# Token-id column of the first feed-forward pass's dispatch rows moved from Pool to ScalarE, with new waits in `place` and wider spacing of the shared-expert units

A Trainium2 kernel in raw Bass, reviewed for correctness before it was run.

## The reference

~~~python
import numpy as np
import jax
import jax.numpy as jnp
def _softmax(x, axis=-1):
    return jax.nn.softmax(x, axis=axis)
def _gelu(x):
    return jax.nn.gelu(x, approximate=True)
def _silu(x):
    return jax.nn.silu(x)
def _sigmoid(x):
    return jax.nn.sigmoid(x)
def _layernorm(x, axis=-1, eps=1e-05):
    m = jnp.mean(x, axis=axis, keepdims=True)
    v = jnp.var(x, axis=axis, keepdims=True)
    return (x - m) / jnp.sqrt(v + eps)
def _scatter_add(tgt, idx, src, axis=0):
    return tgt.at[idx].add(src)
def _segment_sum(src, seg, n):
    return jax.ops.segment_sum(src, seg, n)
kernel_name = 'mk_macaron_d1_jaxref_r8_869317'
def setup_inputs(seed: int=0):
    np.random.seed(seed)
    _w = jnp.asarray
    def _L0_attn_setup():
        import math
        import jax, jax.numpy as jnp
        import numpy as np
        B, L, HID = (2, 256, 256)
        H = 16
        D = HID // H
        EPS = 1e-06
        ROPE_BASE = 10000.0
        BETA_MIN, BETA_MAX = (0.8, 0.9995)
        def _rope_cache(seq_len, dim):
            half = dim // 2
            inv_freq = 1.0 / ROPE_BASE ** (jnp.arange(half, dtype=jnp.float32) / float(half))
            t = jnp.arange(seq_len, dtype=jnp.float32)
            freqs = t[:, None] * inv_freq[None, :]
            return (jnp.cos(freqs), jnp.sin(freqs))
        def _apply_rope(x, cos, sin):
            half = x.shape[-1] // 2
            xe, xo = (x[..., :half], x[..., half:])
            c = cos[None, None]
            s = sin[None, None]
            return jnp.concatenate([xe * c - xo * s, xe * s + xo * c], axis=-1)
        def _deltanet(x, Wq, Wk, Wv, Wg, bg, Wo, bo):
            Bb, Ll, _ = x.shape
            split = lambda t: t.reshape(Bb, Ll, H, D).transpose(0, 2, 1, 3)
            q = split(x @ Wq)
            k = split(x @ Wk)
            v = split(x @ Wv)
            cos, sin = _rope_cache(Ll, D)
            q = _apply_rope(q, cos, sin)
            k = _apply_rope(k, cos, sin)
            beta = jax.nn.sigmoid(x @ Wg + bg)
            beta = jnp.clip(beta, BETA_MIN, BETA_MAX).transpose(0, 2, 1)
            phi_q = jax.nn.elu(q) + 1.0
            phi_k = jax.nn.elu(k) + 1.0
            pq = phi_q.transpose(2, 0, 1, 3)
            pk = phi_k.transpose(2, 0, 1, 3)
            vt = v.transpose(2, 0, 1, 3)
            bt = beta.transpose(2, 0, 1)
            S0 = jnp.zeros((Bb, H, D, D), jnp.float32)
            z0 = jnp.zeros((Bb, H, D), jnp.float32)
            def step(carry, inp):
                S, z = carry
                pq_t, pk_t, v_t, b_t = inp
                S = S * b_t[..., None, None] + pk_t[..., :, None] * v_t[..., None, :]
                z = z * b_t[..., None] + pk_t
                numer = jnp.einsum('bhd,bhde->bhe', pq_t, S)
                denom = jnp.sum(pq_t * z, axis=-1, keepdims=True) + EPS
                return ((S, z), numer / denom)
            (_, _), y = jax.lax.scan(step, (S0, z0), (pq, pk, vt, bt))
            y = y.transpose(1, 0, 2, 3).reshape(Bb, Ll, HID)
            return y @ Wo + bo
        key = jax.random.key(seed)
        ks = jax.random.split(key, 6)
        sc = 1.0 / math.sqrt(HID)
        return {'x': jax.random.normal(ks[0], (B, L, HID), jnp.float32), 'Wq': jax.random.normal(ks[1], (HID, HID), jnp.float32) * sc, 'Wk': jax.random.normal(ks[2], (HID, HID), jnp.float32) * sc, 'Wv': jax.random.normal(ks[3], (HID, HID), jnp.float32) * sc, 'Wg': jax.random.normal(ks[4], (HID, H), jnp.float32) * sc, 'bg': jnp.full((H,), math.log(0.98 / (1.0 - 0.98)), jnp.float32), 'Wo': jax.random.normal(ks[5], (HID, HID), jnp.float32) * sc, 'bo': jnp.zeros((HID,), jnp.float32)}
    _L0_attn_in = _L0_attn_setup()
    def _L0_ffn_setup():
        import jax, jax.numpy as jnp
        import numpy as np
        B, L, D = (2, 128, 256)
        E, K = (8, 2)
        H, HS = (176, 352)
        key = jax.random.key(seed)
        ks = jax.random.split(key, 9)
        s = 0.02
        return {'x': jax.random.normal(ks[0], (B, L, D), dtype=jnp.float32), 'gate_w': jax.random.normal(ks[1], (E, D), dtype=jnp.float32) * s, 'w_gate': jax.random.normal(ks[2], (E, D, H), dtype=jnp.float32) * s, 'w_up': jax.random.normal(ks[3], (E, D, H), dtype=jnp.float32) * s, 'w_down': jax.random.normal(ks[4], (E, H, D), dtype=jnp.float32) * s, 'shgate_w': jax.random.normal(ks[5], (D,), dtype=jnp.float32) * s, 'shw_gate': jax.random.normal(ks[6], (D, HS), dtype=jnp.float32) * s, 'shw_up': jax.random.normal(ks[7], (D, HS), dtype=jnp.float32) * s, 'shw_down': jax.random.normal(ks[8], (HS, D), dtype=jnp.float32) * s}
    _L0_ffn_in = _L0_ffn_setup()
    _d = {'L0_attn_x': _L0_attn_in['x'], 'L0_attn_Wq': _L0_attn_in['Wq'], 'L0_attn_Wk': _L0_attn_in['Wk'], 'L0_attn_Wv': _L0_attn_in['Wv'], 'L0_attn_Wg': _L0_attn_in['Wg'], 'L0_attn_bg': _L0_attn_in['bg'], 'L0_attn_Wo': _L0_attn_in['Wo'], 'L0_attn_bo': _L0_attn_in['bo'], 'L0_ffn_gate_w': _L0_ffn_in['gate_w'], 'L0_ffn_w_gate': _L0_ffn_in['w_gate'], 'L0_ffn_w_up': _L0_ffn_in['w_up'], 'L0_ffn_w_down': _L0_ffn_in['w_down'], 'L0_ffn_shgate_w': _L0_ffn_in['shgate_w'], 'L0_ffn_shw_gate': _L0_ffn_in['shw_gate'], 'L0_ffn_shw_up': _L0_ffn_in['shw_up'], 'L0_ffn_shw_down': _L0_ffn_in['shw_down']}
    _x0 = _d['L0_attn_x']
    _d['L0_attn_x'] = jax.random.normal(jax.random.fold_in(jax.random.key(seed), 1), (4, 1024, 256), dtype=_x0.dtype)
    del _x0
    return _d
def reference(L0_attn_x, L0_attn_Wq, L0_attn_Wk, L0_attn_Wv, L0_attn_Wg, L0_attn_bg, L0_attn_Wo, L0_attn_bo, L0_ffn_gate_w, L0_ffn_w_gate, L0_ffn_w_up, L0_ffn_w_down, L0_ffn_shgate_w, L0_ffn_shw_gate, L0_ffn_shw_up, L0_ffn_shw_down):
    def _L0_attn_ref(x, Wq, Wk, Wv, Wg, bg, Wo, bo):
        import math
        import jax, jax.numpy as jnp
        import numpy as np
        B, L, HID = (2, 256, 256)
        H = 16
        D = HID // H
        EPS = 1e-06
        ROPE_BASE = 10000.0
        BETA_MIN, BETA_MAX = (0.8, 0.9995)
        def _rope_cache(seq_len, dim):
            half = dim // 2
            inv_freq = 1.0 / ROPE_BASE ** (jnp.arange(half, dtype=jnp.float32) / float(half))
            t = jnp.arange(seq_len, dtype=jnp.float32)
            freqs = t[:, None] * inv_freq[None, :]
            return (jnp.cos(freqs), jnp.sin(freqs))
        def _apply_rope(x, cos, sin):
            half = x.shape[-1] // 2
            xe, xo = (x[..., :half], x[..., half:])
            c = cos[None, None]
            s = sin[None, None]
            return jnp.concatenate([xe * c - xo * s, xe * s + xo * c], axis=-1)
        def _deltanet(x, Wq, Wk, Wv, Wg, bg, Wo, bo):
            Bb, Ll, _ = x.shape
            split = lambda t: t.reshape(Bb, Ll, H, D).transpose(0, 2, 1, 3)
            q = split(x @ Wq)
            k = split(x @ Wk)
            v = split(x @ Wv)
            cos, sin = _rope_cache(Ll, D)
            q = _apply_rope(q, cos, sin)
            k = _apply_rope(k, cos, sin)
            beta = jax.nn.sigmoid(x @ Wg + bg)
            beta = jnp.clip(beta, BETA_MIN, BETA_MAX).transpose(0, 2, 1)
            phi_q = jax.nn.elu(q) + 1.0
            phi_k = jax.nn.elu(k) + 1.0
            pq = phi_q.transpose(2, 0, 1, 3)
            pk = phi_k.transpose(2, 0, 1, 3)
            vt = v.transpose(2, 0, 1, 3)
            bt = beta.transpose(2, 0, 1)
            S0 = jnp.zeros((Bb, H, D, D), jnp.float32)
            z0 = jnp.zeros((Bb, H, D), jnp.float32)
            def step(carry, inp):
                S, z = carry
                pq_t, pk_t, v_t, b_t = inp
                S = S * b_t[..., None, None] + pk_t[..., :, None] * v_t[..., None, :]
                z = z * b_t[..., None] + pk_t
                numer = jnp.einsum('bhd,bhde->bhe', pq_t, S)
                denom = jnp.sum(pq_t * z, axis=-1, keepdims=True) + EPS
                return ((S, z), numer / denom)
            (_, _), y = jax.lax.scan(step, (S0, z0), (pq, pk, vt, bt))
            y = y.transpose(1, 0, 2, 3).reshape(Bb, Ll, HID)
            return y @ Wo + bo
        return _deltanet(x, Wq, Wk, Wv, Wg, bg, Wo, bo)
    def _L0_ffn_ref(x, gate_w, w_gate, w_up, w_down, shgate_w, shw_gate, shw_up, shw_down):
        import jax, jax.numpy as jnp
        import numpy as np
        B, L, D = (2, 128, 256)
        E, K = (8, 2)
        H, HS = (176, 352)
        b, l, d = x.shape
        xf = x.reshape(-1, d)
        logits = jnp.einsum('td,ed->te', xf.astype(jnp.float32), gate_w)
        probs = jax.nn.softmax(logits.astype(jnp.float32), axis=-1)
        weights, indices = jax.lax.top_k(probs, K)
        weights = (weights / weights.sum(-1, keepdims=True)).astype(x.dtype)
        onehot = jax.nn.one_hot(indices, E, dtype=x.dtype)
        combine = jnp.einsum('tk,tke->te', weights, onehot)
        g = jnp.einsum('td,edh->teh', xf, w_gate)
        u = jnp.einsum('td,edh->teh', xf, w_up)
        h = jax.nn.silu(g) * u
        out = jnp.einsum('teh,ehd,te->td', h.astype(jnp.float32), w_down.astype(jnp.float32), combine.astype(jnp.float32))
        sgate = jax.nn.sigmoid(xf @ shgate_w)[:, None]
        sh = jax.nn.silu(xf @ shw_gate) * (xf @ shw_up) @ shw_down
        out = out + (sgate * sh).astype(jnp.float32)
        return out.astype(x.dtype).reshape(b, l, d)
    x = L0_attn_x
    x = x + 0.5 * _L0_ffn_ref(_layernorm(x, axis=-1), L0_ffn_gate_w, L0_ffn_w_gate, L0_ffn_w_up, L0_ffn_w_down, L0_ffn_shgate_w, L0_ffn_shw_gate, L0_ffn_shw_up, L0_ffn_shw_down)
    x = x + _L0_attn_ref(_layernorm(x, axis=-1), L0_attn_Wq, L0_attn_Wk, L0_attn_Wv, L0_attn_Wg, L0_attn_bg, L0_attn_Wo, L0_attn_bo)
    x = x + 0.5 * _L0_ffn_ref(_layernorm(x, axis=-1), L0_ffn_gate_w, L0_ffn_w_gate, L0_ffn_w_up, L0_ffn_w_down, L0_ffn_shgate_w, L0_ffn_shw_gate, L0_ffn_shw_up, L0_ffn_shw_down)
    return x
_drawn_inputs = setup_inputs
def setup_inputs(seed=0):
    import zlib
    import numpy as np
    out = dict(_drawn_inputs(seed))
    spreads = {'L0_attn_bg': (3.891820192337036, 0.2), 'L0_attn_bo': (0.0, 0.1)}
    factors = {'L0_attn_Wq': 3.128,
     'L0_attn_Wg': 2.952,
     'L0_ffn_gate_w': 6.897,
     'L0_ffn_w_gate': 6.031,
     'L0_ffn_w_up': 5.977,
     'L0_ffn_w_down': 5.959,
     'L0_ffn_shgate_w': 8.0,
     'L0_ffn_shw_gate': 5.836,
     'L0_ffn_shw_up': 5.763,
     'L0_ffn_shw_down': 5.757}
    for name, (base, spread) in spreads.items():
        noise = np.random.default_rng([zlib.crc32(name.encode()), seed]).standard_normal(out[name].shape)
        drawn = base * np.exp(spread * noise) if base else spread * noise
        out[name] = jnp.asarray(drawn.astype(out[name].dtype))
    for name, factor in factors.items():
        out[name] = (out[name] * factor).astype(out[name].dtype)
    return out
~~~

## The kernel before

This version passed the check below.

Parts that the change does not touch are left out, as marked.

~~~python
import concourse.bass as bass
from concourse import mybir
from collections import namedtuple
from contextlib import ExitStack
import numpy as np
F32 = mybir.dt.float32
F32R = mybir.dt.float32r
U32 = mybir.dt.uint32
I32 = mybir.dt.int32
BF16 = mybir.dt.bfloat16
ALU = mybir.AluOpType
ACT = mybir.ActivationFunctionType
AX = mybir.AxisListType
B, L, D = 4, 1024, 256
HEADS, DH = 16, 16
E, HE, HS = 8, 176, 352
P = 128
KD = D // P
GT = 4
GN = GT * P
NT = B * L // P
NG = NT // GT
CB = L // P
NR = E + 2
VW = DH + 2
QKV = 3 * D
CG = 32
LN_EPS, DEN_EPS = 1e-5, 1e-6
BETA_MIN, BETA_MAX = 0.8, 0.9995
SLOTS = 2 * NT + E - 1
ROWS = B * L + P
XW = D + 3
YROWS = 2 * B * L + 2 * P * SLOTS
HALF = GN // 2
HJ = (P, P, HS - 2 * P)
REST = HE - P
DUP = 64
ROUND = 12582912.0
C_ID = 0
C_IOTA = C_ID + P
C_HALF = C_IOTA + SLOTS + 1
C_RESET = C_HALF + GT
C_BASE = C_RESET + E * (GT + 1)
C_FIRST = C_BASE + E
C_CAUSAL = C_FIRST
C_ONES = C_CAUSAL + P
C_BLOCK = C_ONES + P
C_ROPE = C_BLOCK + 2 * VW
C_PAR = C_ROPE + CB * 16
C_TOK = C_PAR + 2
C_OWN = C_TOK + NT
C_EXP = C_OWN + GT
C_ROW = C_EXP + 2 * P
C_ALL = C_ROW + E
# ... lines 55 to 93 left out
RINGS = {"feed": dict(T=(0, 1, 2), GU=(3, 4, 5), PY=(6, 7)),
         "experts": dict(T=(0, 1, 2, 3, 4), G=(5, 6, 7)),
         "attend": dict(QK=(5,), V=(6,), T=(7,), O=(4,), W=(0,), D=(1,), B=(2,), R=(3,), GU=(1,), PY=(6,))}
EARLY = (("l", 31), ("e", 32), ("l", 32), ("e", 33), ("l", 33))
AHEAD = 2
LAG = 2
SLOT_OF = ((0, 1, 2, 3, 4, 0, 1, 2), (0, 2, 1, 3, 0, 2, 1, 4))
A_SLOT = (0, 2)
XN_OF = {"F": (0, 1, 2, 4, 5), "A": (0,), "R": (3, 1)}
SUMS_FIRST = (5, 6, 7)
WP_AT = (10, 20)
XGD, YSD = 6, 4
FILL = {-12: 2, -11: 1, -9: 2, -7: 2, -6: 1, -5: 2, -4: 2}
def getr(table, key):
    return table.setdefault(key, [])
class Plan:
# ... lines 110 to 187 left out
    def rows(self, f):
        each = [(c, k) for c in range(GT) for k in range(2)]
        return [[x] for x in each] if f == 0 else [each[i:i + 2] for i in range(0, len(each), 2)]
    def downs(self, f, g, x):
        if self.phase == "attend":
            return 0
        return self.units - len(self.pending) + ((1 if g > 0 else -1) if f == 0 else (2 * x[0] + x[1]) * 2 // 3)
    def shared(self, f, g):
        return [lambda hf=hf, j=j: self.unit(f, g, hf, j) for hf in range(2) for j in range(3)]
    def unit(self, f, g, hf, j):
        m = self.units
        self.units += 1
        self.take(("gu", f, g, hf, j), "GU")
        self.add("gate_up", f, g, SLOT_OF[f][g], hf, j, m)
# ... lines 202 to 215 left out
    def flow(self, f, done):
        steps = []
        for g in range(NG):
            todo = list(zip((-6, 3, 5, 9, 9.5, 14, 16.5, 17, 17.5, 21.5, 23.5, *(25 + 1.25 * i for i in range(2 * GT))), self.before(f, g) + self.route(f, g)))
            if g == 1:
# ... lines 221 to 240 left out
    def experts(self, f):
        self.phase = "experts"
        self.units_by[f] = self.units
        self.add("expert_start", f)
        for j in range(XGD):
# ... lines 246 to 256 left out
                self.take(("y", f, j - 2))
                self.add("expert_down", f, j - 2)
            if f == 1 and j == 4:
                self.end_back[0][0]()
            if f == 0 and j in WP_AT:
                self.add("split", NP - KD + WP_AT.index(j))
            if j + 2 < SLOTS:
                self.xg(f, j + 2)
            if j + XGD < SLOTS:
                self.add("fetch", f, j + XGD)
    def xg(self, f, j):
        self.take(("xg", f, j))
        self.add("expert_x", f, j)
    def stage(self):
        def prepare(k):
            self.add("split", k)
            if k + 2 < NP:
                self.add("load", k + 2)
                self.add("rows", k + 2)
        self.add("load", 0)
        self.add("load", 1)
        self.add("rows", 0)
        self.add("rows", 1)
        units = [s for g in range(6) for s in self.shared(0, g)]
        head = 31
        self.weave(self.flow(0, {}), [(2.9, lambda: prepare(0)), (8, lambda: prepare(1)), (8.5, lambda: self.add("gates"))],
                   [(14 + 4.9 * (k - 2), lambda k=k: prepare(k)) for k in range(2, NP - KD)],
                   [(12.5 + 2.9 * u, s) for u, s in enumerate(units[:head])])
        self.table(0, units[head:])
        self.experts(0)
        self.phase = "feed"
        self.attention(self.shared(0, 7) + self.shared(0, 6))
        self.phase = "feed"
        units = [s for g in range(NG) for s in self.shared(1, g)]
        head = 21
        todo = [list(zip(at, steps)) for at, steps in self.end]
        self.weave(*todo, [(13.8, lambda: self.count(1)), (16, lambda: self.slots(1, 1)), (18.2, lambda: self.slots(1, 2))], [(.2 + 2.2 * u, s) for u, s in enumerate(units[len(EARLY):head])])
        self.flush()
        self.experts(1)
        self.phase = "feed"
        rest = units[head:]
        for k, s in zip((3, 7), self.end_back[1]):
            rest.insert(k, s)
        ready_now = [g for g in range(NG) if 6 * (g + 1) <= head]
        for groups in (SUMS_FIRST, ready_now, [g for g in range(NG) if g not in ready_now and g not in SUMS_FIRST]):
            for k in range(2):
                for g in groups:
                    self.add("sum", 1, g, k)
        for g in (*ready_now, SUMS_FIRST[0], *(g for g in range(NG) if g not in ready_now and g not in SUMS_FIRST), *SUMS_FIRST[1:]):
            for hf in range(2):
                self.add("store", g, hf)
        for s in rest:
            s()
        self.flush()
    def attention(self, fill):
# ... lines 312 to 317 left out
        for i in range(NT):
            put(early, i - 11, lambda i=i: (i < GT and self.add("combine", i), self.add("tile_sum", i // GT, i % GT)))
            put(late, i - 11, lambda i=i: self.add("tile_mean", i // GT, i % GT))
            put(early, i - 10, lambda i=i: self.add("tile_variance", i // GT, i % GT))
        for g in range(NG):
            r = []
            first = 4 * g
# ... lines 325 to 333 left out
            put(early, first - 2, lambda g=g: self.add("beta_decay", g))
            put(begin if g < NG - 1 else late, first - 1 - g // (NG - 1), lambda g=g: self.add("decay_copy", g))
        for g in range(1, NG):
            put(late, 4 * g - 16, lambda g=g: self.add("sum", 0, g, 0))
            put(late, 4 * g - 14, lambda g=g: self.add("sum", 0, g, 1))
# ... lines 339 to 342 left out
        for i in range(NT):
            put(late, i + 2, lambda i=i: self.add("row_mean", i // GT, i % GT))
            put(end, i + 2, lambda i=i: self.add("row_variance", i // GT, i % GT))
        for g in range(NG - 1):
            t, steps = 4 * g, self.later(g)
            where = ((early, 6), (end, 6), (early, 7), (early, 8), (early, 8), (early, 9), (late, 9), (early, 10), (late, 10), (early, 11), (late, 11),
                     (late, 11), (late, 12), (late, 13 if g < NG - 4 else 12), (late, 14 if g < NG - 4 else 13))
            if g == NG - 2:
                where = ((late, 5), (end, 5), (early, 6), (late, 6), (late, 6), (early, 7), (late, 7), (late, 7), (early, 8), (late, 8), (end, 8))
            for (w, k), s in zip(where, steps):
                put(w, t + k, s)
        for (w, k), s in zip(EARLY, self.shared(1, 0)):
            put({"e": early, "l": late}[w], k, s)
        again = [self.again(g) for g in range(NG)]
        for (w, k), s in zip(((late, 26), (late, 28)), again[0]):
            put(w, k, s)
        for (w, k), s in zip(((end, 29), (late, 31)), again[1]):
            put(w, k, s)
        self.end = [((0, 2.1, 2.2, 2.3), self.later(NG - 2)[11:]), ((-1, 2, 2.05, 6.7, 6.8, 9, 10, 10.1, 10.5, 13.5, 13.7, 14, 14.1, 14.2, 14.3), self.later(NG - 1))]
        self.end += [(at, again[g]) for g, at in ((2, (1, 5)), (3, (1.2, 12)), (4, (5, 24)), (7, (14,)), (5, (17.5, 30)))]
        self.end_back = again[6][:1], again[6][1:] + again[7][1:]
# ... lines 364 to 442 left out
NP = 2 + E + E + KD
# ... lines 444 to 447 left out
def build(nc, x_d, wq_d, wk_d, wv_d, wg_d, bg_d, wo_d, bo_d, gw_d, eg_d, eu_d, ed_d, sgw_d, sg_d, su_d, sd_d, c_d, pad_d, xs_d, y_d, xt_d, out_d):
# ... lines 449 to 451 left out
    with ctx:
        def sb(name, shape, dt=F32):
            return ctx.enter_context(nc.sbuf_tensor(name, shape, dt))
        def sem(name):
            return ctx.enter_context(nc.semaphore(name))
        X = sb("X", [P, NT, D])
        CN = sb("CN", [P, C_ALL])
        SGU = [sb(f"SGU{k}", [P, 2, KD, HS], F32R) for k in "hl"]
        SD = sb("SD", [P, 3, D])
        EGU = [sb(f"EGU{k}", [P, E, KD, 2 * HE], F32R) for k in "hl"]
        ED = [sb(f"ED{k}", [P, E, D], F32R) for k in "hl"]
        ER = sb("ER", [P, E, D], F32R)
        with nc.sbuf_tensor("SHARED", [P, 2 * KD * QKV], F32) as SHARED:
            pass
        WP = [sb(f"WP{k}", [P, KD, QKV], F32R) for k in "hl"]
        WO = sb("WO", [P, KD, D])
        WR = sb("WR", [P, KD, CG])
        WG = sb("WG", [P, KD, CG])
        BO = sb("BO", [P, D])
        HBG = sb("HBG", [P, 1])
        ST = sb("ST", [P, GT, 6])
        MV = sb("MV", [P, GT, 2])
        SUMA = sb("SUMA", [P, GT])
        NMA = sb("NMA", [P, 2, GT])
        VARA = sb("VARA", [P, 2, GT])
        VE = sb("VE", [P, 2, GT])
        NM = sb("NM", [P, 2, GT])
        RS = sb("RS", [P, GT])
        NB = sb("NB", [P, GT])
        SUMR = sb("SUMR", [P, GT])
        NMR = sb("NMR", [P, 2, GT])
        VARR = sb("VARR", [P, 2, GT])
        RSR = sb("RSR", [P, NT])
        NBR = sb("NBR", [P, NT])
        LG = sb("LG", [P, GT, NR])
        TOP = sb("TOP", [P, GT, 8])
        IDX = sb("IDX", [P, GT, 8], U32)
        TOPI = sb("TOPI", [P, 2, GT])
        GAP = sb("GAP", [P, GT])
        SGC = sb("SGC", [P, NT])
        POSU = sb("POSU", [P, 2, NT], U32)
        POS = sb("POS", [P, 2, GT])
        EID = sb("EID", [1, SLOTS], I32)
        ROWI = sb("ROWI", [1, SLOTS], I32)
        PADI = sb("PADI", [1, E], I32)
        EIDB = sb("EIDB", [P, SLOTS])
        OFFS = sb("OFFS", [P, SLOTS])
        SECOND = sb("SECOND", [P, 2])
        DEST = sb("DEST", [P, SLOTS], U32)
        SLOTW = 2 * KD * GN
        ZN = 5 * SLOTW
        ZH = ZN + 3 * GT * XW
        ZT = ZH + 1408
        ZR = ZT + 1472
        ZS = ZR + 464
        SIZE = ZS + 2 * QKV
        with nc.sbuf_tensor("MEMR", [P, SIZE], F32R) as MEMR:
            pass
        MEM = sb("MEM", [P, SIZE])
# ... lines 511 to 519 left out
        XT = [[part(KD * GN, F32R).rearrange("p (k n) -> p k n", k=KD) for _ in range(2)] for _ in range(5)]
        XTP = [MEM[:, (2 * k + 1) * KD * GN:(2 * k + 2) * KD * GN] for k in range(5)]
        part = zone(ZN, ZH)
        XN = [part(GT * XW).rearrange("p (c d) -> p c d", c=GT) for _ in range(3)]
        part = zone(ZH, ZT)
        HU = [part(HALF) for _ in range(3)]
        TH = [part(HALF) for _ in range(2)]
        part = zone(ZS, SIZE)
        STG = [part(QKV) for _ in range(2)]
        part = zone(ZT, ZR)
        CMPE = part(SLOTS * (E - 1)).rearrange("p (j e) -> p j e", e=E - 1)
        CNT, TILES, CUM, SHIFT = (part(E) for _ in range(4))
        DIFF = part(E - 1)
        LINE = part(SLOTS)[0:1]
        UNUSED = part(SLOTS)
        part = zone(ZT, ZR)
        XTF = part(KD * GN).rearrange("p (k n) -> p k n", k=KD)
        part = zone(ZR, ZS)
        HOT = part(2 * GT * E).rearrange("p (k t e) -> p k t e", k=2, e=E)
        TMP = part(2 * GT * E).rearrange("p (k t e) -> p k t e", k=2, e=E)
        MEMB, RUN = (part(E * (GT + 1)).rearrange("p (e t) -> p e t", e=E) for _ in range(2))
        LT = part(P)
        SQR = part(D // 2).bitcast(BF16)
        part = zone(ZN, ZR)
        XG = [part(XW) for _ in range(XGD)]
        YS = [part(D) for _ in range(YSD)]
        TE = [part(HE) for _ in range(2)]
        H = [part(2 * P) for _ in range(2)]
        WT = part(SLOTS)
        XGR, HTR = ([[part(D, F32R).rearrange("p (k t) -> p k t", k=2) for _ in range(2)] for _ in range(2)] for _ in range(2))
        part = zone(3 * SLOTW, ZN)
        RC, RT = part(2 * D), part(2 * D)
        QK = [part(2 * D) for _ in range(2)]
        VA = [part(HEADS * VW).rearrange("p (h d) -> p h d", d=VW) for _ in range(3)]
        YG = [part(2 * D).rearrange("p (k d) -> p k d", k=2) for _ in range(2)]
# ... lines 555 to 558 left out
        SQ = part(D // 2).bitcast(BF16)
        part = zone(ZT, ZR)
        QT, KT = ([part(2 * P).rearrange("p (a t) -> p a t", a=2) for _ in range(2)] for _ in range(2))
        BT, DP = part(P), part(P)
        EN = part(GT)
        IDEC = [part(GT * HEADS).rearrange("p (c h) -> p c h", c=GT) for _ in range(2)]
        PT = [part(2 * GT).rearrange("p (a c) -> p a c", a=2) for _ in range(2)]
        DN, RD = part(HEADS), part(HEADS)
        part = zone(ZH - GT * XW, ZH)
        QM = [part(4 * P).rearrange("p (a o t) -> p a o t", a=2, o=2) for _ in range(2)]
        part = zone(ZS, SIZE)
        OS = part(4 * P)
        XTR = part(KD * GN).rearrange("p (k n) -> p k n", k=KD)
        SQ0 = XTR[:, 0, 0:D // 2].bitcast(BF16)
        part = zone(SLOTW, 2 * SLOTW)
        AM = [part(8 * P).rearrange("p (b i t) -> p b i t", b=2, i=4) for _ in range(2)]
        part = zone(ZH, ZT)
        U = [part(4 * VW).rearrange("p (a n) -> p a n", a=2) for _ in range(2)]
        DS = part(4 * VW).rearrange("p (a n) -> p a n", a=2)
        Y = part(D).rearrange("p (h d) -> p h d", d=DH)
        YT = part(D).rearrange("p (k t) -> p k t", k=KD)
        HU = (HU, [SHARED[:, k * HALF:(k + 1) * HALF] for k in range(3)])
        TH = (TH, [SHARED[:, (3 + k) * HALF:(4 + k) * HALF] for k in range(2)])
        part = zone(ZT - D // 2, ZT)
        SQS = part(D // 2).bitcast(BF16)
        PSA = ctx.enter_context(nc.psum_tensor("PSA", [P, 8 * 512], F32))
        PS = [PSA[:, k * 512:(k + 1) * 512] for k in range(8)]
        SCORES = PSA[:, 0:4 * 512].rearrange("p (b i t) -> p b i t", b=4, i=4)
# ... lines 587 to 705 left out
        def _(sp):
            for c in range(GT):
                sp.dma_start(X[:, c:c + 1, :], xt_view[:, c:c + 1, :]).then_inc(s_first[c], 16)
            sp.dma_start(CN[:, 0:C_FIRST], c_d[:, 0:C_FIRST]).then_inc(s_const, 16)
            def load(k):
                if k >= 2:
# ... lines 712 to 720 left out
            def rows(k):
                g = k + 1
                if g < NG:
                    sp.dma_start(X[:, g * GT:(g + 1) * GT, :], xt_view[:, g * GT:(g + 1) * GT, :]).then_inc(s_x[g], 16)
                if k == 0:
# ... lines 726 to 729 left out
                if k == 1:
                    sp.dma_start(CN[:, C_FIRST:C_ALL], c_d[:, C_FIRST:C_ALL]).then_inc(s_tables, 16)
                if k == NP - 1:
                    sp.dma_start(BO[:, :], bo_d.rearrange("(a n) -> a n", a=1).broadcast_to([P, D])).then_inc(s_bo, 16)
                    sp.dma_start(WO[:, :, :], wo_d.rearrange("(k p) n -> p k n", p=P)).then_inc(s_wo, 16)
            def slots(f, part):
# ... lines 736 to 738 left out
                _, ends = nc.values_load_multi_w_load_instructions(PADI[0:1, 0:E], engines=[mybir.EngineType.SP], min_val=0, max_val=E * ROWS - P,
                                                                   skip_runtime_bounds_check_because="rows that were counted")
                for e, row in enumerate(ends):
                    sp.dma_start(xs_d[bass.ds(row, P), :].rearrange("(a b) d -> a (b d)", a=16), pad_d[e].rearrange("(a b) d -> a (b d)", a=16)).then_inc(s_padw, 16)
            def fetch(f, j):
                if j == 0:
                    for k in range(len(XN)):
                        for h in range(2):
                            if stored(f_end(f), k) > 0:
# ... lines 748 to 776 left out
            def store(g, hf):
                if g in SUMS_FIRST:
                    taken(sp, ("py", 1, g, hf))
                else:
                    sp.wait_ge(s_sum[1][g], sums(1, g))
                tiles = slice(g * GT + 2 * hf, g * GT + 2 * hf + 2)
                sp.dma_start(ot_view[:, tiles, :], X[:, tiles, :]).then_inc(s_store, 16)
            run(plan, {"load": load, "rows": rows, "slots": slots, "fetch": fetch, "collect": collect, "turned_store": turned_store, "turned_back": turned_back, "store": store})
            sp.wait_ge(s_store, 32 * NG)
        @block.gpsimd
        def _(pool):
            pool.wait_ge(s_prep, 3)
# ... lines 789 to 798 left out
            def stats(r):
# ... lines 800 to 805 left out
                elif n.kind == "A":
                    pool.wait_ge(s_asq, GT * (n.g + 1))
                    var, mean = VARA[:, h, :], NMA[:, h, :]
                else:
                    pool.wait_ge(s_var, r + 1)
                if n.kind != "R":
                    prev = [i for i in range(r) if norms[i].kind in "FA"]
                    if prev:
                        pool.wait_ge(s_xn, prev[-1] + 1)
                if n.kind != "F":
                    if figures(r) > 0:
                        pool.wait_ge(s_rstd, figures(r))
                    nc.gpsimd.tensor_scalar(NM[:, h, :], mean, 16.0, None, ALU.mult)
                    nc.gpsimd.tensor_scalar(VE[:, h, :], var, LN_EPS, None, ALU.add).then_inc(s_eps, 1)
                    pool.wait_ge(s_eps, figures(r) - NG + 1)
                nc.gpsimd.tensor_tensor(rs, VE[:, h, :], CN[:, C_HALF:C_HALF + GT], ALU.pow).then_inc(s_pow, 1)
                pool.wait_ge(s_pow, figures(r) + 1)
                nc.gpsimd.tensor_tensor(nb, NM[:, h, :], rs, ALU.mult).then_inc(s_rstd, 1)
            def bias(i):
                if i == 0:
                    pool.wait_ge(s_bo, 16)
                if i % GT == 0:
                    pool.wait_ge(s_xn, norm_a[i // GT] + 1)
                nc.gpsimd.tensor_tensor(X[:, i, :], X[:, i, :], BO[:, :], ALU.add).then_inc(s_boa, 1)
            def place(r):
                n = norms[r]
                q = n.f * NG + n.g
                pool.wait_ge(s_e2, q + 1)
                nc.gpsimd.tensor_copy(XN[n.xn][:, :, D], CN[:, C_TOK + n.g * GT:C_TOK + (n.g + 1) * GT]).then_inc(s_row, 1)
                pool.wait_ge(s_row, q + 1)
                pool.wait_ge(s_pos, q + 1)
            def scatter(r, c, k, downs):
                n = norms[r]
                i = n.g * GT + c
                if downs > 0:
                    pool.wait_ge(s_dn, downs)
                pool.indirect_dma_start(out=xs_d, out_offset=bass.IndirectOffsetOnAxis(ap=POSU[:, k, i:i + 1], axis=0),
                                        in_=XN[n.xn][:, c, :], in_offset=None).then_inc(s_sct[n.xn][c // 2], 16)
            def expert_start(f):
                for k in range(len(XN)):
                    for h in range(2):
                        if stored(f_end(f), k) > 0:
                            pool.wait_ge(s_sct[k][h], stored(f_end(f), k))
                pool.wait_ge(s_dn, plan.units_by[f])
                for k in range(2):
                    h = nc.gpsimd.memset(H[k][:, :], 0.0)
                h.then_inc(s_pads, 1)
            def expert_down(f, j):
                taken(pool, ("y", f, j))
                pool.wait_ge(s_dest, f * SLOTS + j + 1)
                pool.indirect_dma_start(out=y_d[f], out_offset=bass.IndirectOffsetOnAxis(ap=DEST[:, j:j + 1], axis=0),
                                        in_=YS[j % YSD], in_offset=None).then_inc(s_ys[j % YSD], 16)
            def sum_(f, g, k):
                if k == 0 and g == (1, SUMS_FIRST[0])[f]:
                    for q in range(YSD):
                        pool.wait_ge(s_ys[q], y_stores(f, q))
                if k == 0 and not (f == 1 and g in SUMS_FIRST):
# ... lines 863 to 868 left out
            def attend_start():
                for k in range(3):
                    h = nc.gpsimd.memset(VA[k][:, :, :], 1.0)
                h.then_inc(s_start, 1)
            def proj(n):
                taken(pool, ("qk", n))
                nc.gpsimd.tensor_tensor(RC, RC, RT, ALU.add).then_inc(s_ro, 1)
            def scale_v(n):
                va = VA[n % 3]
# ... lines 878 to 880 left out
                pool.wait_ge(s_vc, n + 1)
                nc.gpsimd.tensor_tensor(va[:, :, 0:DH], va[:, :, 0:DH], bc(idec, 2, DH), ALU.mult)
                nc.gpsimd.tensor_copy(va[:, :, DH], idec).then_inc(s_va, 1)
            def state(n):
                taken(pool, ("ds", n))
                u = U[n % 2]
                if n % CB == 0:
                    nc.gpsimd.tensor_tensor(u, DS, block2, ALU.mult).then_inc(s_u, 1)
                else:
                    g, c = (n - 1) // GT, (n - 1) % GT
                    nc.gpsimd.tensor_tensor(u, U[(n - 1) % 2], bc(PT[g % 2][:, :, c], 2, 2 * VW), ALU.mult)
                    nc.gpsimd.tensor_tensor(DS, DS, block2, ALU.mult).then_inc(s_dsm, 1)
                    pool.wait_ge(s_dsm, n // CB * (CB - 2) + n % CB)
                    nc.gpsimd.tensor_tensor(u, u, DS, ALU.add).then_inc(s_u, 1)
            run(plan, {"gates": gates, "stats": stats, "bias": bias, "place": place, "scatter": scatter, "expert_start": expert_start, "expert_down": expert_down, "sum": sum_, "attend_start": attend_start,
                       "proj": proj, "scale_v": scale_v, "state": state})
        @block.scalar
        def _(act):
            a = nc.scalar.activation
            act.wait_ge(s_prep, 4)
            a(VARR[:, 1, 0:1], VARR[:, 0, 0:1], ACT.Silu)
            def split(k):
                act.wait_ge(s_stage[k % 2], arrive[k])
                if k == 2 + E:
                    act.wait_ge(s_clear, 1)
                if k == NP - KD:
                    for x in (4, 5):
                        for h in range(2):
                            act.wait_ge(s_sct[x][h], stored(f_end(0), x))
                for rows, x, y, W, which in pieces[k][1]:
                    a(targets(W, which)[0], STG[k % 2][0:rows, x:y], ACT.Copy).then_inc(s_whi, 1)
            def scale(r, half):
                n = norms[r]
                if half == 0:
                    act.wait_ge(s_rstd, figures(r) + 1)
                    if n.kind == "R" and n.xn == 3:
                        act.wait_ge(s_cmb, GT)
                    if n.used is not None:
                        ready(act, ("xt", n.used, KD - 1))
                if stored(r, n.xn) > 0:
                    act.wait_ge(s_sct[n.xn][half], stored(r, n.xn))
                rs, nb = (RSR[:, n.g * GT:(n.g + 1) * GT], NBR[:, n.g * GT:(n.g + 1) * GT]) if n.kind == "R" else (RS, NB)
                for c in range(2 * half, 2 * half + 2):
                    last = a(XN[n.xn][:, c, 0:D], X[:, n.g * GT + c, :], ACT.Identity, bias=nb[:, c:c + 1], scale=rs[:, c:c + 1])
                if half == 1:
                    last.then_inc(s_xn, 1)
            def xt(r, k):
                n = norms[r]
                t = ready(act, ("xt", r, k))
                if n.kind == "R":
                    if k == 0 and n.g > 0:
                        ready(act, ("rout", [q for q in range(r) if norms[q].kind == "R"][-1]))
                        act.wait_ge(s_turned, 16 * n.g)
                    a(XTR[:, k, :], t[:, :], ACT.Copy).then_inc(free(("xt", r, k)), 1)
                    return
                if k == 0 and n.before is not None:
                    ready(act, n.before)
                if n.kind == "F":
                    if k == 0 and n.g > 0:
                        ready(act, ("rout", [q for q in range(r) if norms[q].kind == "F"][-1]))
                    a(XTF[:, k, :], t[:, :], ACT.Copy)
                a(XT[n.slot][0][:, k, :], t[:, :], ACT.Copy).then_inc(s_xh, 1)
            def turned_split(g):
                slot, _, q = plan.backs[g]
                act.wait_ge(s_back[slot], 16 * (q + 1))
                a(XT[slot][0].rearrange("p k n -> p (k n)"), XTP[slot], ACT.Copy).then_inc(s_bh, 1)
            def rout(r):
                t = ready(act, ("rout", r))
                n = norms[r]
                if n.f * NG + n.g > 0:
                    prev = [q for q in range(r) if norms[q].kind in "FR"][-1]
                    ready(act, ("logit", prev))
                a(LT, t[:, 0:P], ACT.Copy).then_inc(free(("rout", r)), 1)
            def logit(r):
                n = norms[r]
                q = n.f * NG + n.g
                t = ready(act, ("logit", r))[:, 0:P].rearrange("p (c e) -> p c e", c=GT)
                if q > 0:
                    act.wait_ge(s_hot, q)
                a(LG[:, :, :], t[:, :, 0:NR], ACT.Copy).then_inc(free(("logit", r)), 1)
            def weights(r):
                n = norms[r]
                q = n.f * NG + n.g
                act.wait_ge(s_gap, q + 1)
                a(XN[n.xn][:, :, D + 2], GAP[:, :], ACT.Tanh, scale=0.5)
                a(SGC[:, n.g * GT:(n.g + 1) * GT], LG[:, :, E], ACT.Tanh, scale=0.5).then_inc(s_e2, 1)
                act.wait_ge(s_e2, q + 1)
                a(SGC[:, n.g * GT:(n.g + 1) * GT], SGC[:, n.g * GT:(n.g + 1) * GT], ACT.Copy, scale=0.25, bias=0.25).then_inc(s_sgc, 1)
            def tile_sum(g, c):
                if g > 0:
                    act.wait_ge(s_sum[1][g], sums(0, g))
                else:
                    act.wait_ge(s_cmb, c + 1)
                if g + c > 0:
                    act.wait_ge(s_asm, g * GT + c)
                a(SQS, X[:, g * GT + c, :], ACT.Copy, accum_out=SUMA[:, c:c + 1]).then_inc(s_asm, 1)
            def tile_mean(g, c):
                act.wait_ge(s_asm, g * GT + c + 1)
                a(NMA[:, g % 2, c:c + 1], SUMA[:, c:c + 1], ACT.Copy, scale=-1.0 / (16 * D)).then_inc(s_anm, 1)
            def tile_variance(g, c):
                act.wait_ge(s_anm, g * GT + c + 1)
                if g + c > 0:
                    act.wait_ge(s_asq, g * GT + c)
                a(SQ0 if g < 3 else SQ, X[:, g * GT + c, :], ACT.Square, bias=NMA[:, g % 2, c:c + 1], scale=1.0 / 16, accum_out=VARA[:, g % 2, c:c + 1]).then_inc(s_asq, 1)
            def row_mean(g, c):
                taken(act, ("wo", g * GT + c))
                a(NMR[:, g % 2, c:c + 1], SUMR[:, c:c + 1], ACT.Copy, scale=-1.0 / (16 * D)).then_inc(s_nm, 1)
            def row_variance(g, c):
                act.wait_ge(s_nm, g * GT + c + 1)
# ... lines 990 to 992 left out
            def gate_up(f, g, slot, hf, j, m):
                h = HJ[j]
                t = ready(act, ("gu", f, g, hf, j))
                if m >= 2:
                    taken(act, units[m - 2])
                a(TH[f][m % 2][0:h, :], t[0:h, 0:HALF], ACT.Silu).then_inc(s_th, 1)
            def expert_x(f, j):
# ... lines 1000 to 1002 left out
                if j >= 2:
                    ready(act, ("g", f, j - 2))
                a(XGR[j % 2][0][:, :, :], t[:, 0:D].rearrange("p (k t) -> p k t", k=KD), ACT.Copy).then_inc(s_xgh, 1)
            def expert_up(f, j):
                t = ready(act, ("g", f, j))
# ... lines 1008 to 1010 left out
            def expert_turn(f, j):
                t = ready(act, ("ht", f, j))
                if j >= 2:
                    ready(act, ("y", f, j - 2))
                a(HTR[j % 2][0][:, :, :], t[:, 0:D].rearrange("p (k t) -> p k t", k=2), ACT.Copy).then_inc(s_hth, 1)
            def expert_down(f, j):
                t = ready(act, ("y", f, j))
# ... lines 1018 to 1020 left out
                act.wait_ge(s_dest, f * SLOTS + j + 1)
                a(YS[j % YSD], t[:, 0:D], ACT.Copy, scale=WT[:, j:j + 1]).then_inc(free(("y", f, j)), 1)
            def beta_tanh(g):
                t = ready(act, ("beta", g))
                if g == 0:
                    act.wait_ge(s_hbg, 1)
                else:
                    act.wait_ge(s_dp, g)
                a(BT, t[:, 0:P], ACT.Tanh, bias=HBG[:, 0:1], scale=0.5).then_inc(free(("beta", g)), 1)
                taken(act, ("beta", g))
                a(BT, BT, ACT.Copy, scale=0.5, bias=0.5).then_inc(s_bt, 1)
            def proj(n):
                t = ready(act, ("v", n))
                if n >= 3:
                    act.wait_ge(s_av, 2 * (n - 3) + 2)
                else:
                    act.wait_ge(s_start, 1)
                a(VA[n % 3][:, :, 0:DH], t[:, 0:D].rearrange("p (h d) -> p h d", h=HEADS), ACT.Copy).then_inc(free(("v", n)), 1)
                taken(act, ("v", n))
                act.sem_inc(s_vc, 1)
# ... lines 1041 to 1045 left out
            def turn(n):
                t = ready(act, ("turn", n))[:, :].rearrange("p (a b t) -> p a b t", a=2, b=2)
                if n >= 2:
                    act.wait_ge(s_av, 2 * (n - 2) + 2)
                a(KT[n % 2], t[:, 1], ACT.Copy)
                for odd in range(2):
                    a(QM[n % 2][:, :, odd, :], t[:, 0], ACT.Copy, scale=CN[:, C_PAR + odd:C_PAR + odd + 1])
                g, c = (n - 1) // GT, (n - 1) % GT
                if n % CB:
# ... lines 1055 to 1058 left out
            def state(n):
                t = ready(act, ("ds", n))
                act.wait_ge(s_u, states(n))
                a(DS, t[:, 0:4 * VW].rearrange("p (a n) -> p a n", a=2), ACT.Copy).then_inc(free(("ds", n)), 1)
            def o_copy(n):
                act.wait_ge(s_av, 2 * n + 2)
                if n >= 1:
                    ready(act, ("back", n - 1))
                a(OS, PS[at["o", n].bank], ACT.Copy).then_inc(free(("o", n)), 1)
            def wo_turn(n):
                t = ready(act, ("wo_turn", n))
                if n >= 1:
                    ready(act, ("wo", n - 1))
                a(YT, t[:, 0:D].rearrange("p (k t) -> p k t", k=KD), ACT.Copy).then_inc(free(("wo_turn", n)), 1)
            run(plan, {"split": split, "turned_split": turned_split, "scale": scale, "xt": xt, "rout": rout, "logit": logit, "weights": weights, "tile_sum": tile_sum, "tile_mean": tile_mean, "tile_variance": tile_variance, "row_mean": row_mean, "row_variance": row_variance, "gate_up": gate_up, "state": state, "expert_x": expert_x, "expert_up": expert_up,
                       "expert_turn": expert_turn, "expert_down": expert_down, "beta_tanh": beta_tanh, "proj": proj, "phi_exp": phi_exp, "turn": turn,
                       "o_copy": o_copy, "wo_turn": wo_turn})
        @block.vector
        def _(dve):
# ... lines 1078 to 1151 left out
            def shared_add(f, g, hf, m):
# ... lines 1153 to 1157 left out
                if hf == 0:
                    dve.wait_ge(s_sgc, f * NG + g + 1)
                settle()
                for c in range(2):
# ... lines 1162 to 1172 left out
            def slots(f, part):
# ... lines 1174 to 1180 left out
                v.tensor_scalar(PADI[:, :], t[0:1, 0:E], 1.0, None, ALU.add)
                v.tensor_tensor(CNT, t[:, 0:E], CN[:, C_ROW:C_ROW + E], ALU.subtract).then_inc(free(("count", f)), 1)
                settle()
                v.tensor_scalar(TILES, CNT, 63.5, 1.0 / P, ALU.add, ALU.mult)
# ... lines 1185 to 1249 left out
            def beta_decay(g):
# ... lines 1251 to 1254 left out
                settle()
                v.tensor_scalar(EN, CN[:, C_OWN:C_OWN + GT], DP[:, P - 1:P], None, ALU.mult).then_inc(s_dp, 1)
            def decay_copy(g):
                t = ready(dve, ("decay", g))
# ... lines 1259 to 1304 left out
        def _(pe):
            mm = nc.tensor.matmul
            PASSES = ((0, 0), (0, 1), (1, 0))
            def split_done(k):
                pe.wait_ge(s_wlo[k % 2], low_by(k))
            def xt(r, k):
                t = fresh(pe, ("xt", r, k))
                if k == 0:
                    pe.wait_ge(s_xn, r + 1)
                for c in range(GT):
                    last = nc.tensor.transpose(t[:, c * P:(c + 1) * P], XN[norms[r].xn][:, c, k * P:(k + 1) * P], ident)
# ... lines 1316 to 1544 left out
_INS = ["L0_attn_x", "L0_attn_Wq", "L0_attn_Wk", "L0_attn_Wv", "L0_attn_Wg", "L0_attn_bg", "L0_attn_Wo", "L0_attn_bo",
        "L0_ffn_gate_w", "L0_ffn_w_gate", "L0_ffn_w_up", "L0_ffn_w_down", "L0_ffn_shgate_w", "L0_ffn_shw_gate",
        "L0_ffn_shw_up", "L0_ffn_shw_down"]
def kernel(**inputs):
# ... lines 1549 to 1552 left out
    for name in _INS:
        a = np.ascontiguousarray(inputs[name])
        arrays[f"in_{name}"] = a
        args.append(nc.dram_tensor(f"in_{name}", a.shape, mybir.dt.from_np(a.dtype), kind="ExternalInput").ap())
    c = constants()
    arrays["in_constants"] = c
    args.append(nc.dram_tensor("in_constants", c.shape, F32, kind="ExternalInput").ap())
    c = pads()
    arrays["in_pads"] = c
    args.append(nc.dram_tensor("in_pads", c.shape, F32, kind="ExternalInput").ap())
    args.append(nc.dram_tensor("expert_in", (E * ROWS + P, XW), F32).ap())
    args.append([nc.dram_tensor(f"expert_out{f}", (YROWS, D), F32).ap() for f in range(2)])
    args.append(nc.dram_tensor("turned", (NG, P, KD * GN), F32).ap())
    args.append(nc.dram_tensor("out", (B, L, D), F32, kind="ExternalOutput").ap())
# ... lines 1567 to 1570 left out
~~~

## The change

Each dispatched row carries its token number in column D of `XN`. For the first feed-forward pass this column is now filled by ScalarE at the end of `scale`, so Pool no longer makes a copy and a self-wait before each group's scatters. Pool's `place` then waits only for the finished normalised rows (`s_xn`) and the positions (`s_pos`), and the `s_row` count for the later pass is rebased by NG. The shared-expert units of the opening stage are spaced at 3.15 instead of 2.9 to fit the new engine balance.

~~~diff
--- before.py
+++ after.py
@@ -280,9 +280,9 @@
         units = [s for g in range(6) for s in self.shared(0, g)]
         head = 31
         self.weave(self.flow(0, {}), [(2.9, lambda: prepare(0)), (8, lambda: prepare(1)), (8.5, lambda: self.add("gates"))],
                    [(14 + 4.9 * (k - 2), lambda k=k: prepare(k)) for k in range(2, NP - KD)],
-                   [(12.5 + 2.9 * u, s) for u, s in enumerate(units[:head])])
+                   [(12.5 + 3.15 * u, s) for u, s in enumerate(units[:head])])
         self.table(0, units[head:])
         self.experts(0)
         self.phase = "feed"
         self.attention(self.shared(0, 7) + self.shared(0, 6))
@@ -829,11 +829,14 @@
                 nc.gpsimd.tensor_tensor(X[:, i, :], X[:, i, :], BO[:, :], ALU.add).then_inc(s_boa, 1)
             def place(r):
                 n = norms[r]
                 q = n.f * NG + n.g
-                pool.wait_ge(s_e2, q + 1)
-                nc.gpsimd.tensor_copy(XN[n.xn][:, :, D], CN[:, C_TOK + n.g * GT:C_TOK + (n.g + 1) * GT]).then_inc(s_row, 1)
-                pool.wait_ge(s_row, q + 1)
+                if n.kind == "F":
+                    pool.wait_ge(s_xn, r + 1)
+                else:
+                    pool.wait_ge(s_e2, q + 1)
+                    nc.gpsimd.tensor_copy(XN[n.xn][:, :, D], CN[:, C_TOK + n.g * GT:C_TOK + (n.g + 1) * GT]).then_inc(s_row, 1)
+                    pool.wait_ge(s_row, q + 1 - NG)
                 pool.wait_ge(s_pos, q + 1)
             def scatter(r, c, k, downs):
                 n = norms[r]
                 i = n.g * GT + c
@@ -922,8 +925,10 @@
                 rs, nb = (RSR[:, n.g * GT:(n.g + 1) * GT], NBR[:, n.g * GT:(n.g + 1) * GT]) if n.kind == "R" else (RS, NB)
                 for c in range(2 * half, 2 * half + 2):
                     last = a(XN[n.xn][:, c, 0:D], X[:, n.g * GT + c, :], ACT.Identity, bias=nb[:, c:c + 1], scale=rs[:, c:c + 1])
                 if half == 1:
+                    if n.kind == "F":
+                        last = a(XN[n.xn][:, :, D], CN[:, C_TOK + n.g * GT:C_TOK + (n.g + 1) * GT], ACT.Copy)
                     last.then_inc(s_xn, 1)
             def xt(r, k):
                 n = norms[r]
                 t = ready(act, ("xt", r, k))
~~~

## The check

The check is the build for the chip, then a run in the instruction-level simulator with its race detector on. The run must end, and the outputs must be finite and agree with the reference within bounds. The ways it can end:

A. it passes
B. a data race: two accesses to the same memory (SBUF, PSUM or DRAM) that nothing orders, a PSUM bank conflict among them
C. a semaphore race: a wait that different increments can meet, or an increment or clear that is not ordered with a wait and can change what the wait sees
D. deadlock or hang: instructions wait on each other for ever, whether the build finds the cycle, the simulator stops, or the run times out
E. NaN or inf turns up in an output or on the way
F. wrong values: finite, but they differ from the reference by more than the check allows
G. a read of memory that was never written or still holds another tile's data, or an access out of bounds
H. the build refuses the kernel: no space, an operand or instruction that the hardware rules do not allow, or a check of the builder such as low-precision accumulation
I. the chip stops the program with an error

## The review, before the run

**Source of the new copy (least trusted).** The new instruction reads `CN[:, C_TOK + n.g * GT:...]` on ScalarE. CN arrives in two DMAs. `CN[:, 0:C_FIRST]` raises `s_const`, and `CN[:, C_FIRST:C_ALL]` raises `s_tables`. With SLOTS = 71, C_FIRST = 128+72+4+40+8 = 252. C_TOK = 252+128+128+36+128+2 = 674, so it lies in the second DMA.

SP issues that second DMA only in `rows(1)`. It follows four X tiles, the first CN part, `load(0)`, `load(1)` and X groups 1 and 2.

For r = 0 the waits ahead of the copy on ScalarE are these:
- `s_prep`.
- `s_stage` for `split(0)`, whose DMA is issued before the tables.
- `s_rstd >= 1`, which Pool raises in `stats(0)` from `s_var` and C_HALF, a first-part column.

No shown ScalarE line waits on `s_tables`, and ScalarE has no hidden lines this early. Only a Pool or VectorE wait before the first `s_rstd` could supply the order. That would hold the first norm behind about 2.7 MB of loads and defeat both the split of CN and the per-tile `s_first`.

The old Pool read came after `s_e2`, behind the first group's routing and behind `gates`, so it could inherit the order. The new read comes in `scale(0, 1)`, before `gates` at 8.5.

Rough times: at about 360 GB/s plus 2 µs the tables land near 9–10 µs. The copy runs near 8 µs, after about 0.5 MB of X, the statistics and four ACTIVATEs. The copy may therefore read bytes not yet written. Even if the DMA wins, nothing orders the two. The Trainium skill's DMA page says only the full completion increment shows that data has landed.

**Column D+2.** `weights` writes `XN[n.xn][:, :, D + 2]` with Tanh, and the next ScalarE instruction raises `s_e2`. `scatter` sends the whole row `XN[n.xn][:, c, :]`, D+2 included. The old `place` waited on `s_e2`; the F branch now waits on `s_xn`, which is raised before `weights`, and on `s_pos`. For these two waits to cover it, VectorE must have synchronised with a ScalarE instruction later than `weights` before it raises `s_pos`. A unit's `s_th` between weights and positions may give that while units flow. It is incidental. This is a second possible race of the same kind.

**Checked and found sound.**
- Reuse of column D: `scale` waits `s_sct[n.xn][half]` for both halves before the half-1 copy, so earlier scatters have read the row.
- `s_xn` is still raised once per norm, now on the copy. ScalarE finishes in order, so `s_xn >= r + 1` covers columns 0..D.
- `s_row` is now raised only for R: with q = NG + g, `q + 1 - NG` = g + 1, which matches. A hidden waiter with the old count would hang, but none is visible.
- Shapes: both sides are [P, GT] fp32 in SBUF, the output stepping XW. A ScalarE Copy is legal there, and token numbers up to 4095 are exact.
- PE transposes read only columns below D.
- Unit spacing: unit 30 moves from 99.5 to 107. Units use the GU and PY rings, while the router tiles use T. XT slots 0, 1 and 2 are reused by groups 5, 6 and 7, and their units finish by about 28, 47 and 66, well ahead. `downs` is computed from the plan itself, and the remaining units follow in `table`. A cycle looks unlikely.

**Outcome.** The race detector should object to the CN read against the table DMA. If a check on unwritten bytes fires first, it would appear as NaN or as an uninitialised read.

A 0.16, B 0.58, C 0.02, D 0.05, E 0.06, F 0.03, G 0.08, H 0.01, I 0.01

Forecast: B

## The result

The version read memory that it had not written, or went out of bounds.

~~~text
RuntimeError: Attempt to read data for sbuf tensor CN (id: 7) accessed memory that's uninitialized
~~~

## The repair

A later version passed the same check. Against the failing version:

~~~diff
--- before.py
+++ after.py
@@ -824,24 +824,22 @@
             def bias(i):
                 if i == 0:
                     pool.wait_ge(s_bo, 16)
                 if i % GT == 0:
                     pool.wait_ge(s_xn, norm_a[i // GT] + 1)
                 nc.gpsimd.tensor_tensor(X[:, i, :], X[:, i, :], BO[:, :], ALU.add).then_inc(s_boa, 1)
             def place(r):
                 n = norms[r]
                 q = n.f * NG + n.g
-                if n.kind == "F":
-                    pool.wait_ge(s_xn, r + 1)
-                else:
+                if n.kind == "R":
                     pool.wait_ge(s_e2, q + 1)
                     nc.gpsimd.tensor_copy(XN[n.xn][:, :, D], CN[:, C_TOK + n.g * GT:C_TOK + (n.g + 1) * GT]).then_inc(s_row, 1)
-                    pool.wait_ge(s_row, q + 1 - NG)
+                pool.wait_ge(s_row, q + 1)
                 pool.wait_ge(s_pos, q + 1)
             def scatter(r, c, k, downs):
                 n = norms[r]
                 i = n.g * GT + c
                 if downs > 0:
                     pool.wait_ge(s_dn, downs)
                 pool.indirect_dma_start(out=xs_d, out_offset=bass.IndirectOffsetOnAxis(ap=POSU[:, k, i:i + 1], axis=0),
                                         in_=XN[n.xn][:, c, :], in_offset=None).then_inc(s_sct[n.xn][c // 2], 16)
             def expert_start(f):
@@ -920,20 +918,18 @@
                         act.wait_ge(s_cmb, GT)
                     if n.used is not None:
                         ready(act, ("xt", n.used, KD - 1))
                 if stored(r, n.xn) > 0:
                     act.wait_ge(s_sct[n.xn][half], stored(r, n.xn))
                 rs, nb = (RSR[:, n.g * GT:(n.g + 1) * GT], NBR[:, n.g * GT:(n.g + 1) * GT]) if n.kind == "R" else (RS, NB)
                 for c in range(2 * half, 2 * half + 2):
                     last = a(XN[n.xn][:, c, 0:D], X[:, n.g * GT + c, :], ACT.Identity, bias=nb[:, c:c + 1], scale=rs[:, c:c + 1])
                 if half == 1:
-                    if n.kind == "F":
-                        last = a(XN[n.xn][:, :, D], CN[:, C_TOK + n.g * GT:C_TOK + (n.g + 1) * GT], ACT.Copy)
                     last.then_inc(s_xn, 1)
             def xt(r, k):
                 n = norms[r]
                 t = ready(act, ("xt", r, k))
                 if n.kind == "R":
                     if k == 0 and n.g > 0:
                         ready(act, ("rout", [q for q in range(r) if norms[q].kind == "R"][-1]))
                         act.wait_ge(s_turned, 16 * n.g)
                     a(XTR[:, k, :], t[:, :], ACT.Copy).then_inc(free(("xt", r, k)), 1)
@@ -962,18 +958,22 @@
                 t = ready(act, ("logit", r))[:, 0:P].rearrange("p (c e) -> p c e", c=GT)
                 if q > 0:
                     act.wait_ge(s_hot, q)
                 a(LG[:, :, :], t[:, :, 0:NR], ACT.Copy).then_inc(free(("logit", r)), 1)
             def weights(r):
                 n = norms[r]
                 q = n.f * NG + n.g
                 act.wait_ge(s_gap, q + 1)
                 a(XN[n.xn][:, :, D + 2], GAP[:, :], ACT.Tanh, scale=0.5)
+                if n.kind == "F":
+                    if n.g == 0:
+                        act.wait_ge(s_tables, 16)
+                    a(XN[n.xn][:, :, D], CN[:, C_TOK + n.g * GT:C_TOK + (n.g + 1) * GT], ACT.Copy).then_inc(s_row, 1)
                 a(SGC[:, n.g * GT:(n.g + 1) * GT], LG[:, :, E], ACT.Tanh, scale=0.5).then_inc(s_e2, 1)
                 act.wait_ge(s_e2, q + 1)
                 a(SGC[:, n.g * GT:(n.g + 1) * GT], SGC[:, n.g * GT:(n.g + 1) * GT], ACT.Copy, scale=0.25, bias=0.25).then_inc(s_sgc, 1)
             def tile_sum(g, c):
                 if g > 0:
                     act.wait_ge(s_sum[1][g], sums(0, g))
                 else:
                     act.wait_ge(s_cmb, c + 1)
                 if g + c > 0:
~~~

## Which parts matter

Each of these was run through the same check:

- only the part of the repair at lines 833 to 838 (from `if n.kind == "F":`) of the failing version: read memory that it had not written, or went out of bounds, as before
- only the part of the repair at lines 929 to 930 (from `if n.kind == "F":`) of the failing version: read memory that it had not written, or went out of bounds ("RuntimeError: Attempt to read data for sbuf tensor MEM (id: 54) accessed memory that's partially uninitialized")
- only the part of the repair at lines 971 to 971 (from `a(SGC[:, n.g * GT:(n.g + 1) * GT], LG[:, :, E], ACT.Tanh, scale=0.5).t`) of the failing version: read memory that it had not written, or went out of bounds, as before
- the repair without its part at lines 833 to 838 (from `if n.kind == "F":`) of the failing version: failed with a data race ("RaceCondition: Single-core race (core 0) / READ(MEM) without proper synchronization with prior op WRITE(MEM) which is Pool instruction #295, but this READ is only synchronized with Pool instructions through #292. The current op is SDMA packets on SWDGE queue 0 (qPoolDynamic) engines 0,1,2,3,4,5,6,7,8,9,10,11,12,13,14,15 (#157 on engine 0). / Prior Instruction I-3542 :  PL TensorCopy wait:S[weights_tanh]>=9 out=[dt.float32@MEM_set+9460:[[18228, 128], [259, 4]]] in=[dt.float32@CN_set+674:[[974, 128], [1, 4]]]  update:S[row_numbers]++1")
- the repair without its part at lines 929 to 930 (from `if n.kind == "F":`) of the failing version: read memory that it had not written, or went out of bounds, as before
- the repair without its part at lines 971 to 971 (from `a(SGC[:, n.g * GT:(n.g + 1) * GT], LG[:, :, E], ACT.Tanh, scale=0.5).t`) of the failing version: deadlocked ("DeadlockException: Deadlock detected! / simulate(): machine quiescent with 35 timeline(s) still parked — deadlock: /   core 0 I-12369: parked on DeviceAcquire { device: Engine { engine: PE, component: WAIT_STAGE }, role: OTHER, parts: DeviceParts { mask: 65535, mode: 0 } }")

## Why

**The fault.** The change adds one ScalarE instruction at the end of `scale`: `last = a(XN[n.xn][:, :, D], CN[:, C_TOK + n.g * GT:C_TOK + (n.g + 1) * GT], ACT.Copy)`. It reads the token numbers in CN, and no wait shown on ScalarE stands between it and the DMA that writes them.

CN is filled by two DMAs. `CN[:, 0:C_FIRST]` raises `s_const`, and `CN[:, C_FIRST:C_ALL]` raises `s_tables`. C_FIRST is 252 and C_TOK is 674. The tool's `CN_set+674` in one of the part runs confirms the second number. The token columns therefore belong to the second DMA.

SP issues that DMA only in `rows(1)`. It comes after four X tiles, the first part of CN, `load(0)`, `load(1)` and the X group of `rows(0)`.

The first norm itself does not need that DMA. Its shown path waits on `s_rstd`, which Pool raises in `stats` using C_HALF, a column of the first part. ScalarE therefore reaches the copy while the token columns are still unwritten, and the simulator refuses the read of `CN (id: 7)`. The message names neither the instruction nor the norm. The first first-pass norm is the natural reading, because one DMA fills the columns of every group.

Before the change the read was on Pool in `place`, behind `s_e2`, and that version passed. The shown lines do not reveal which wait gave it its order.

**The repair.**
- The part at lines 929 to 930 removes the copy from `scale`. The repair without this part still read unwritten memory. This part alone moved the error to `MEM (id: 54)`, "partially uninitialized". That fits a scatter of first-pass rows whose column D no shown line writes any more.
- The part at line 971 puts the copy into `weights`, behind `act.wait_ge(s_tables, 16)` at group 0, and raises `s_row`. Later groups follow in ScalarE's order.
- The part at 833 to 838 makes every `place` wait `s_row >= q + 1`.

The last two parts belong together. Without 971, nothing raises `s_row` in the first pass. Pool's first `place` waits for 1, while the only remaining increments stand in the R branch, later in Pool's own program. Pool thus waits for increments it has yet to reach, and the PE instruction that the message names is one of 35 parked timelines, presumably downstream.

Without 833 to 838, the first-pass copies have already carried `s_row` to 8. The R wait `q + 1 - NG` is then 1 at q = 8, which is already met. The scatter is then not ordered after the completion of the copy that waits `weights_tanh>=9`, which is the race reported.

This is a cure. The wait asks for the DMA's full increment, and the later position lets it come after the first norm has gone ahead.

**Unrelated.** The spacing of 3.15 remains in the version that passed.

**Not settled.** The failing version let first-pass scatters go without `s_e2`, although `weights` writes column D + 2. The run of the repair without 833 to 838 kept that branch, and its one report concerns the second pass, which suggests but does not prove that `s_pos` covers it. In the repair `s_row` covers it, since its copy follows the D + 2 write in ScalarE's queue. A bare `s_tables` wait left inside `scale` is also not run.

## On a chip

Yes, it could do harm. If it ran ahead of the DMA, ScalarE would copy whatever bytes SBUF held into column D, and the rows could be dispatched with wrong token numbers; nothing in the printed code would report it. This rests on the code and on the Trainium skill's DMA page, which makes the full completion count the only sign that data has landed; no run shows which side would win on a chip.

## The review in hindsight

The review named the cause exactly: the new `CN[:, C_TOK + ...]` read, the second CN DMA, and no `s_tables` wait on ScalarE. It then chose B at 0.58 and gave G only 0.08.

The step that went wrong is "The race detector should object to the CN read against the table DMA." Its own times said otherwise. It put the tables at "near 9–10 µs" and the copy at "near 8 µs", so the read comes first. That DMA is the only writer of these columns that the code shows, so the read finds bytes never written, and the simulator refuses such a read. The race report in one part run is worded against a "prior op", a write already issued. Here the write had not yet happened. The review mentioned this outcome ("If a check on unwritten bytes fires first") but did not follow its estimate to it.

Two other judgements stand. The spacing of 3.15 is harmless, since the passing version keeps it. The `s_row` rebasing matched the failing version's increments. The suspicion about column D + 2 is not confirmed: the run of the repair that kept the F branch of `place` reported only a second-pass race.

## What to carry to other kernels

When a read moves to another engine or to an earlier point, list every DMA that fills the buffer and find, for the new engine, what orders the read after each one that covers those columns, its own wait or an order inherited through another engine; a table loaded in two pieces needs two such checks. An order that the old place gave does not travel with the instruction. When the unordered read comes before the first write of those bytes, expect this simulator to report unwritten memory rather than a race. When an increment moves between passes, recount every wait on that semaphore: here one mismatch gave a deadlock and another a wait that was already met.
